# A change to a kernel

A Trainium2 kernel in raw Bass. Each change is traced through the code before it is run; then its result is given, and at the end why.

## The inputs

From the reference program:

~~~python
kernel_name = 'mk_gnn_preln_d4_gnn_r16_56ef97'
~~~

The reference program's inputs, by name, type and shape:

~~~text
x: float32 [3125, 128]
src: int32 [100000]
dst: int32 [100000]
edge_weight: float32 [100000]
L0_gnn_W_msg: float32 [2, 256, 256]
L0_gnn_b_msg: float32 [2, 256]
L0_gnn_W_ih: float32 [2, 384, 256]
L0_gnn_W_hh: float32 [2, 384, 128]
L0_gnn_b_ih: float32 [2, 384]
L0_gnn_b_hh: float32 [2, 384]
L1_gnn_W: float32 [128, 128]
L1_gnn_b: float32 [128]
L2_gnn_W_src: float32 [128, 128]
L2_gnn_b_src: float32 [128]
L2_gnn_W_dst: float32 [128, 128]
L2_gnn_b_dst: float32 [128]
L2_gnn_W_v: float32 [128, 128]
L2_gnn_b_v: float32 [128]
L3_gnn_W1: float32 [128, 128]
L3_gnn_b1: float32 [128]
L3_gnn_W_self: float32 [128, 128]
L3_gnn_W_neigh: float32 [128, 128]
L3_gnn_b_sage: float32 [128]
L3_gnn_W2: float32 [128, 128]
L3_gnn_b2: float32 [128]
~~~

## The kernel

This version passes the check below. Parts that the changes do not touch are left out, as marked.

~~~python
import concourse.bass as bass
from concourse import mybir
from contextlib import ExitStack
N = 3125
E = 100000
P = 128
F = 128
NBR = -(-N // P)
NB = 28
NG = NB // 4
TAIL = N - (NBR - 1) * P
TILE = 128
CT = 4
CE = CT * TILE
NC = 196
R = 4
# ... lines 17 to 19 left out
FULL = E // TILE
REST = E - FULL * TILE
# ... lines 22 to 25 left out
NT = -(-E // TILE)
NW = NT // 2
NCH = 7
CW = 512
MC = NCH * CW
X0 = N
PADC = MC - 1
ORDER = [6, 0, 1, 2, 3, 4, 5]
FIRST = [0, 1, 2, 3, 4, 5, 6]
AEV = [2, 1, 3, 4, 5, 6, 7]
GRP = [(b, min(4, NBR - b)) for b in range(0, NBR, 4)]
NQ = NCH * len(GRP)
NTL = NCH * NBR
# ... lines 39 to 46 stand in the diff
    ctx = ExitStack()
    with ctx:
        def sb(name, shape, dt=f32):
            return ctx.enter_context(nc.sbuf_tensor(name, shape, dt))
        def sem(name):
            return ctx.enter_context(nc.semaphore(name))
        def dram(name, shape, dt=f32):
            return nc.dram_tensor(name, shape, dt).ap()
        cut_d = dram("cut_d", (TR * TILE,), bf16)
        wsum_d = dram("wsum_d", (TR * TILE, 1))
        adj_d = dram("adj_d", (ADJ + NT * TILE, 2))
        cnt_d = dram("cnt_d", (NCH, P, NBR, CW), bf16)
        tab_sv = dram("tab_sv", (NBR * P, 2 * F))
        tab_d = dram("tab_d", (NBR * P, F))
        seg_d = dram("seg_d", (TR * TILE,), bf16)
        run_d = dram("run_d", (NC * CE + NB * P, F))
        run_z = run_d.rearrange("(p k e) f -> p k (e f)", p=P, e=7)
        frac_d = dram("frac_d", (NC * CE, 2 * F))
        X = sb("X", [P, NBR, F])
        AH = sb("AH", [P, NBR, 2 * F])
        A = AH[:, :, 0:F]
        H = AH[:, :, F:2 * F]
        V = sb("V", [P, NB, F])
# ... lines 70 to 84 left out
        dst_i, src_i, w_t, dst_f = (VT[:, k * TR:(k + 1) * TR].rearrange("p (b e) -> p b e", e=TILE) for k in range(4))
        dst_i, src_i = dst_i.bitcast(i32), src_i.bitcast(i32)
# ... lines 87 to 89 left out
        prev_i = sb("prev_i", [P, EB], i32)
        prev_f = sb("prev_f", [P, EB])
        zero = sb("zero", [P, TILE], bf16)
        masks = sb("masks", [P, 3, EB, TILE], bf16)
        keep_t, cut_t, seg_t = (masks[:, k, :, :] for k in range(3))
        onesb = sb("onesb", [P, TILE], bf16)
        identb = sb("identb", [P, P], bf16)
        nident = sb("nident", [P, P])
        tfirst_i = sb("tfirst_i", [P, EB], i32)
        head_i = sb("head_i", [P, NB], i32)
        nval = sb("nval", [P, NB])
        nval_i = sb("nval_i", [P, NB], i32)
# ... lines 102 to 104 left out
        gate_i = sb("gate_i", [1, 32], i32)
        cum = sb("cum", [P, NB])
        last_i = sb("last_i", [P, NB], i32)
# ... lines 108 to 114 left out
        rstd = sb("rstd", [P, NB])
        tails = HTx[0:1, 0:2 * TR].rearrange("p (u t) -> p u t", u=2)
        carry = HTx[0:1, 2 * TR:3 * TR + 1]
        cprev = sb("cprev", [P, EB])
        bmul = sb("bmul", [3, NBR * P])
        split3 = sb("split3", [P, NBR, F], bf16)
        iota_c = sb("iota_c", [P, CW])
        hd_i = sb("hd_i", [P, 4], i32)
        hd = sb("hd", [P, 4])
# ... lines 124 to 131 stand in the diff
        ST = sb("ST", [P, 2, CE])
        OSF = sb("OSF", [P, 2, CT, 2 * F])
        OS = OSF[:, :, :, 0:F]
        RB = sb("RB", [P, 2 * CE + 1])
        D01 = sb("D01", [P, 2, 2 * CE])
        GZ = VT[:, 0:R * CE].rearrange("p (s k f) -> p s k f", s=R, f=F)
        HM = VT[:, R * CE:(R + 2) * CE].rearrange("p (s e) -> p s e", s=2)
        DN = HT[:, 0:2 * CE].rearrange("p (s e) -> p s e", s=2)
# ... lines 140 to 142 left out
        big = G[:, :, :, :].rearrange("p a b c -> p (a b c)")
# ... lines 144 to 149 left out
        EV = big[:, 0:2 * 4 * 256].rearrange("p (s k c) -> p s k c", s=2, c=256)
        TF = M2[:, :, :, :].rearrange("p a b c -> p (a b c)")[:, 0:EB * F].rearrange("p (b f) -> p b f", f=F)
        vf = V[:, :, :].rearrange("p b c -> p (b c)")
        P_t = V[:, 0:EB, :]
        lead = V[:, EB:2 * EB, :]
        head_t = V[:, 2 * EB:3 * EB, :]
        S_t = V[:, 3 * EB:4 * EB, :]
        m2 = M2[:, :, :, :].rearrange("p a b c -> p (a b c)")
        src_f, first_t = (m2[:, k * TR:(k + 1) * TR].rearrange("p (b e) -> p b e", e=TILE) for k in range(2))
        src_n = src_e[:, :].bitcast(i32)
        halves = AH[:, :, :].bitcast(bf16)
# ... lines 161 to 169 stand in the diff
        degb = big[:, 0:NBR * P]
        dst_t, prev_t, col_t, tmp_t, sel = vf[:, 0:784], vf[:, 784:784 + 785], vf[:, 1570:1570 + 784], vf[:, 2356:2356 + 784], vf[:, 3140:3140 + P]
        pay = D01[:, :, :].rearrange("p a b -> p (a b)")[:, 0:4 * NW].rearrange("p (w k u) -> p w k u", k=2, u=2)
        mk = masks[:, :, :, :].rearrange("p a b c -> p (a b c)")
        xsp = mk[:, 0:3 * CW].rearrange("p (m k f) -> p m k f", m=3, f=F)
        xdr = mk[:, 3 * CW:4 * CW].rearrange("p (k f) -> p k f", f=F)
        xcol_i = ST[:, :, :].rearrange("p a b -> p (a b)")[:, 0:784].bitcast(i32)
        rb = RB[:, :]
        xcols, xdeg = rb[:, 0:CW], rb[:, CW:2 * CW]
        osf = OSF[:, :, :, :].rearrange("p a b c -> p (a b c)").bitcast(bf16)
        ring = [osf[:, 0:2048], osf[:, 2048:4096], ST[:, :, :].rearrange("p a b -> p (a b)").bitcast(bf16),
                mring[:, :, :].rearrange("p a b -> p (a b)")]
        PS = ctx.enter_context(nc.psum_tensor("PS", [P, 8, 512], f32))
# ... lines 183 to 262 left out
        gstaged = sem("gstaged")
        ggath = [sem(f"ggath{h}") for h in range(R)]
        zeroed = sem("zeroed")
        filled = sem("filled")
        runz = sem("runz")
        hdld = sem("hdld")
        prep2 = sem("prep2")
        keyed = sem("keyed")
        eqd = sem("eqd")
        ddm = sem("ddm")
        payd = sem("payd")
        dupd = sem("dupd")
        spr = sem("spr")
        tld = [sem(f"tld{k}") for k in range(4)]
        cvt = sem("cvt")
        tdone = sem("tdone")
        cnst = [sem(f"cnst{k}") for k in range(4)]
        cld = [sem(f"cld{k}") for k in range(4)]
        gdone = sem("gdone")
        acc = sem("acc")
        aev = sem("aev")
        xev = sem("xev")
        xtr = sem("xtr")
        xrd = sem("xrd")
        ohd = sem("ohd")
        hsr = sem("hsr")
        inv = sem("inv")
        scl = sem("scl")
        block = ctx.enter_context(nc.Block())
        SUM = [0, 1, 2, 4]
        BQ, B2 = 0, 384
        SZ = NBR * P * CW
        adj_v = adj_d[0:ADJ, :].rearrange("(j r c) u -> j r c u", j=NCH, c=CW)
# ... lines 296 to 306 stand in the diff
            for tile, name in ((src_i, "src"), (dst_i, "dst"), (w_t, "edge_weight")):
                nfull = FULL // P
                sp.dma_start(tile[:, 0:nfull, :], a[name][0:nfull * P * TILE].rearrange("(b p e) -> p b e", p=P, e=TILE)).then_inc(eld, 16)
                sp.dma_start(tile[0:FULL - nfull * P, nfull, :], a[name][nfull * P * TILE:FULL * TILE].rearrange("(p e) -> p e", e=TILE)).then_inc(eld, 16)
                sp.dma_start(tile[FULL - nfull * P:FULL - nfull * P + 1, nfull, 0:REST], a[name][FULL * TILE:E].rearrange("(o e) -> o e", o=1)).then_inc(eld, 16)
            def fill(j):
                sp.dma_start(adj_d[j * SZ:(j + 1) * SZ, :].rearrange("(p k c) u -> p k (c u)", p=P, c=CW),
                             rb[:, 0:2 * CW].unsqueeze(1).to_broadcast([P, NBR, 2 * CW])).then_inc(fsem[j], 16)
# ... lines 315 to 322 left out
            sp.dma_start(cut_d.rearrange("(b p e) -> p b e", p=P, e=TILE), cut_t).then_inc(maskst, 16)
            sp.wait_ge(segm, 1)
            sp.dma_start(seg_d.rearrange("(b p e) -> p b e", p=P, e=TILE), seg_t).then_inc(segst, 16)
            sp.wait_ge(wsumd, 1)
            sp.dma_start(wsum_d.rearrange("(b p e) o -> p b (e o)", p=P, e=TILE), S_t).then_inc(wsumst, 16)
            for k in range(4):
                sp.dma_start(run_z[:, k * 29:(k + 1) * 29, :], rb[:, 0:896].unsqueeze(1).to_broadcast([P, 29, 896])).then_inc(runz, 16)
            def adj_load(order, n):
                j, b = order[n // NBR], n % NBR
                sp.dma_start(adj[:, n % 4, :, :], adj_v[j, b * P:(b + 1) * P, :, :]).then_inc(tld[n % 4], 16)
            def cnt_load(q):
                j, (b0, nb) = ORDER[q // len(GRP)], GRP[q % len(GRP)]
                sp.dma_start(ring[q % 4][:, 0:nb * CW].rearrange("p (b c) -> p b c", c=CW), cnt_d[j, :, b0:b0 + nb, :]).then_inc(cld[q % 4], 16)
            def cnt_store(q):
                j, (b0, nb) = FIRST[q // len(GRP)], GRP[q % len(GRP)]
# ... lines 338 to 344 stand in the diff
                        j = FIRST[n // NBR]
                        sp.wait_ge(gdn, sp.value_load(gate_i[0:1, NSG + j:NSG + j + 1], min_val=1, max_val=NSG) if j < 6 else NSG)
                    if n >= 4:
                        sp.wait_ge(cvt, n - 3)
                    adj_load(FIRST, n)
                    while q < NQ and (q // len(GRP)) * NBR + sum(GRP[q % len(GRP)]) <= n - 3:
                        cnt_store(q)
                        q += 1
# ... lines 353 to 367 left out
            def att_pass():
                sp.wait_ge(segst, 16)
                def load(h, c):
                    at = bass.ds(c * CE, CE)
                    sp.dma_start(GZ[:, h, :, :], run_d[at, :].rearrange("(k e) f -> e k f", e=TILE)).then_inc(gld[h], 16)
                    sp.dma_start(mring[:, h, :], cut_d[at].partition_broadcast(P)).then_inc(gld[h], 16)
                    sp.dma_start(sring[:, h, :], seg_d[at].partition_broadcast(P)).then_inc(gld[h], 16)
                def store(q, c):
                    sp.wait_ge(ev, c + 1)
                    sp.dma_start(frac_d[bass.ds(c * CE, CE), :].rearrange("(k e) f -> e k f", e=TILE), OSF[:, q, :, :]).then_inc(odma[q], 16)
                for h in range(R):
                    load(h, h)
                def body(i, first, last):
                    for h in range(R):
                        c = i * R + h
                        if not last:
                            sp.wait_ge(dif, c + 1)
                            load(h, c + R)
                        if not (first and h < 2):
                            store(h % 2, c - 2)
                body(0, True, False)
                with nc.Fori(1, IT - 1, engines=(sp.engine,), head_slot={sp.engine: 0}) as i:
                    body(i, False, False)
                body(IT - 1, False, True)
# ... lines 392 to 403 left out
            at_tiles = run_d[0:NC * CE, :].rearrange("(t e) f -> t (e f)", e=TILE)[:, 0:F]
# ... lines 405 to 413 left out
            sp.dma_start(out[0:(NBR - 1) * P, :].rearrange("(j p) f -> p j f", p=P), X[:, 0:NBR - 1, :]).then_inc(zsem, 16)
            sp.dma_start(out[(NBR - 1) * P:N, :], X[0:TAIL, NBR - 1, :]).then_inc(zsem, 16)
            sp.wait_ge(zsem, 32)
        @block.gpsimd
        def _(pool):
# ... lines 419 to 422 left out
            pool.affine_select(out=nident[:, :], in_=nident[:, :], compare_op=ALU.not_equal, fill=-1.0, base=0,
                               pattern=[[-1, P]], channel_multiplier=1).then_inc(cst2, 1)
            pool.iota(nval_i[:, :], pattern=[[P, NB]], base=0, channel_multiplier=1).then_inc(cst, 1)
            pool.memset(sel, 0.0).then_inc(cst2, 1)
            pool.wait_ge(cst2, 3)
            pool.affine_select(out=sel, in_=sel, compare_op=ALU.not_equal, fill=1.0, base=1 - P,
                               pattern=[[0, P]], channel_multiplier=1).then_inc(cst2, 1)
            pool.iota(xcol_i.rearrange("p (w k) -> p w k", k=2), pattern=[[1, 392], [0, 2]], base=X0, channel_multiplier=0).then_inc(cst2, 1)
            pool.memset(tri[:, :], 1.0).then_inc(cst2, 1)
            pool.wait_ge(cst2, 6)
            pool.affine_select(out=tri[:, :], in_=tri[:, :], compare_op=ALU.is_gt, fill=0.0, base=0,
                               pattern=[[1, P]], channel_multiplier=-1).then_inc(cst2, 1)
            pool.iota(iota_c[:, :].bitcast(i32), pattern=[[1, CW]], base=0, channel_multiplier=0).then_inc(cst2, 1)
            pool.wait_ge(cst, 1)
            pool.affine_select(out=ident[:, :], in_=ident[:, :], compare_op=ALU.not_equal, fill=1.0, base=0,
                               pattern=[[-1, P]], channel_multiplier=1).then_inc(cst, 1)
            def rows_of(dest, table, idx, done):
                pool.indirect_dma_start(dest, None, table, bass.IndirectOffsetOnAxis(ap=idx, axis=0)).then_inc(done, 16)
            pool.iota(spare.bitcast(i32), pattern=[[TILE, NT]], base=ADJ, channel_multiplier=1).then_inc(spr, 1)
            def scatter():
                pool.wait_ge(gated, 1)
                for g in range(NSG):
# ... lines 445 to 451 stand in the diff
                        pool.wait_ge(sgr[(g - 1) % 2], 16 * 2 * GW * ((g - 1) // 2 + 1))
                        pool.sem_inc(gdn, 1)
                pool.wait_ge(sgr[(NSG - 1) % 2], 16 * 2 * GW * ((NSG - 1) // 2 + 1))
                pool.sem_inc(gdn, 1)
            def last_sums():
                pool.wait_ge(lasts, 1)
                pool.wait_ge(wsumst, 16)
                for j in range(NBR):
                    rows_of(wlast[:, j:j + 1], wsum_d, last_i[:, j:j + 1], wg)
            def att_pass():
                pool.wait_ge(mev, MEV_L2 + NG)
                for j in range(NBR):
                    pool.indirect_dma_start(run_d, bass.IndirectOffsetOnAxis(ap=head_i[:, j:j + 1], axis=0), V[:, j, :], None).then_inc(zsc, 16)
# ... lines 465 to 487 left out
        def _(pe):
            def turn4(bank, blocks):
                for k, b in enumerate(blocks):
                    last = nc.tensor.transpose(PS[:, bank, k * P:(k + 1) * P], b, ident[:, :])
# ... lines 492 to 509 left out
            pe.wait_ge(cst2, 4)
            pe.wait_ge(prep2, 1)
            nc.tensor.matmul(PS[:, 6, 0:512], sel, dst_t[:, 0:512], start=True, stop=True)
            nc.tensor.matmul(PS[:, 7, 0:272], sel, dst_t[:, 512:784], start=True, stop=True).then_inc(pst, 1)
            def merge(start, stop):
                def keys(w, r):
                    pe.wait_ge(kstd, w + 1)
                    if not (isinstance(w, int) and w < 2):
                        pe.wait_ge(eqd, w - 1)
# ... lines 519 to 540 stand in the diff
            pe.wait_ge(ldw, 16 * 23)
            for g in range(8):
                n = state["tr"]
                if n >= 2:
                    pe.wait_ge(tre, n - 1)
                turn4(4 + n % 2, [WN[:, b, :] for b in range(4 * g, min(4 * g + 4, NWB))]).then_inc(tr, 1)
                state["tr"] += 1
            pe.wait_ge(tre, state["tr"])
            for t in range(2):
# ... lines 550 to 564 left out
            pe.wait_ge(carryd, 1)
            for b in range(EB):
                last = nc.tensor.matmul(PS[:, 6, b:b + 1], carry[0:1, b * P:(b + 1) * P], ones[0:1, 0:1], start=True, stop=True)
            last.then_inc(pst, 1)
            pe.wait_ge(segm, 1)
            for b in range(EB):
                last = nc.tensor.transpose(PS[:, 4 + b // 4, (b % 4) * P:(b % 4 + 1) * P], head_t[:, b, :], ident[:, :])
            last.then_inc(pst, 1)
            pe.wait_ge(hsr, 1)
# ... lines 574 to 580 stand in the diff
                    if ci >= 2:
                        pe.wait_ge(aev0, ci - 1)
                    for b in range(NBR):
                        q = ci * len(GRP) + b // 4
                        pe.wait_ge(cvt, ci * NBR + b + 1)
                        rhs = ring[q % 4][:, (b % 4) * CW:(b % 4 + 1) * CW]
                        for k, h in enumerate((split1, split2, split3)):
                            nc.tensor.matmul(PS[:, s, :], h[:, b, :], rhs, start=b == 0 and k == 0, stop=b == NBR - 1 and k == 2, skip_group_check=True)
                        last = nc.tensor.matmul(PS[:, 2 + s, :], onesb[:, :], rhs, start=b == 0, stop=b == NBR - 1, skip_group_check=True)
# ... lines 590 to 611 left out
            def prefix():
                pe.wait_ge(degd, 1)
                nc.tensor.matmul(PS[:, 7, 0:NBR], tri[:, :], deg[:, 0:NBR], start=True, stop=True)
                nc.tensor.matmul(PS[:, 7, 32:32 + NBR], ones[:, :], deg[:, 0:NBR], start=True, stop=True).then_inc(pfx, 1)
            def dense_pass(d, tile, after):
                f = {"n": 0}
                def fold(bank, w):
# ... lines 619 to 622 left out
                    for k in range(4):
                        for m in range(3):
                            last = nc.tensor.matmul(PS[:, bank, 0:w], xsp[:, m, k, :], onehot[:, s, k, 0:w], start=False, stop=k == 3 and m == 2, skip_group_check=True)
                    last.then_inc(acc, 1)
                for ci, j in enumerate(ORDER):
                    bank = 6 if ci == 0 else 4 + ci % 2
                    if ci >= 3:
                        pe.wait_ge(aev, NCH * (d - 1) + AEV[ci - 2])
                    for b in range(NBR):
                        tile(ci, b, PS[:, bank, :])
# ... lines 633 to 635 left out
                    else:
                        fold(bank, CW)
# ... lines 638 to 658 left out
            def att_pass():
# ... lines 660 to 685 left out
                def body(i, first, final):
                    for h in range(R):
                        c, q = i * R + h, h % 2
                        if not (final and h == R - 1):
                            front(i + (h + 1) // R, (h + 1) % R, c + 1, first and h < 1)
                        pe.wait_ge(gfront, GF * c + 1)
                        if q == 0:
                            pe.wait_ge(carried, i * (R // 2) + h // 2 + 1)
                        if not (first and h < 2):
                            pe.wait_ge(gback, GB * (c - 2) + GB)
                        nc.tensor.matmul(PS[:, 4 + q, :], ident[:, :], RB[:, q * CE:(q + 1) * CE], start=True, stop=False)
                        nc.tensor.matmul(PS[:, 4 + q, :], nident[:, :], RB[:, q * CE + 1:(q + 1) * CE + 1], start=False, stop=False)
                        nc.tensor.matmul(PS[:, q, :], nident[:, :], RB[:, q * CE + 1:(q + 1) * CE + 1], start=False, stop=True, skip_group_check=True)
                        nc.tensor.matmul(PS[:, 4 + q, :], identb[:, :], mring[:, h, :], start=False, stop=True).then_inc(dif, 1)
                        if not (final and h == R - 1):
                            lift(1 - q, c + 1)
                            values((h + 1) % R, c + 1, first and h < 1)
                        if not (first and h < 2):
                            turn_back(q, c - 2, first)
# ... lines 705 to 707 left out
                body(0, True, False)
                with nc.Fori(1, IT - 1, engines=(pe.engine,), head_slot={pe.engine: 0}) as i:
                    body(i, False, False)
                body(IT - 1, False, True)
# ... lines 712 to 808 left out
        def _(act):
# ... lines 810 to 822 left out
            def take_agg(d, cols, raw, after):
                raw()
                nc.scalar.activation(xcols[:, 0:NW], PS[:, 6, X0 - 6 * CW:X0 - 6 * CW + NW], ACT.Copy).then_inc(xev, 1)
                for n, ci in enumerate([1, 0, 2, 3, 4, 5, 6]):
                    j, bank = ORDER[ci], 6 if ci == 0 else 4 + ci % 2
                    act.wait_ge(acc, NCH * (d - 1) + n + 1)
                    nc.scalar.activation(cols[:, j * CW:j * CW + KB(j) * P], PS[:, bank, 0:KB(j) * P], ACT.Copy).then_inc(aev, 1)
# ... lines 830 to 834 left out
            def att_pass():
# ... lines 836 to 847 left out
                def body(i, first, final):
                    for h in range(R):
                        c, q = i * R + h, h % 2
                        if not (final and h == R - 1):
                            fifth(1 - q, c + 1, first and h < 1)
                        act.wait_ge(dif, c + 1)
                        nc.scalar.activation(PS[:, 4 + q, :], PS[:, 4 + q, :], ACT.Exp)
                        if not (first and h < 2):
                            act.wait_ge(gback, GB * (c - 2) + GB)
                        nc.scalar.activation(D01[:, q, CE:2 * CE], PS[:, q, :], ACT.Exp).then_inc(gx, 1)
                        if first and h >= 2:
                            take_out(q, c - 2, None)
                        elif not first:
                            take_out(q, c - 2, i * 2 + h // 2 - 1)
                fifth(0, 0, True)
                body(0, True, False)
                with nc.Fori(1, IT - 1, engines=(act.engine,), head_slot={act.engine: 0}) as i:
                    body(i, False, False)
                body(IT - 1, False, True)
# ... lines 867 to 884 left out
            ends = a["dst"][0:(NW - 1) * WIN].rearrange("(w e) -> w e", e=WIN)
            for k, (p0, w0, n) in enumerate(((1, 0, 127), (0, 127, 128), (0, 255, 128), (0, 383, NW - 1 - 383))):
                act.dma_start(hd_i[p0:p0 + n, k:k + 1], ends[w0:w0 + n, WIN - 1:WIN], allow_slow_non_contiguous=True).then_inc(hdld, 16)
            ends = a["dst"][0:FULL * TILE].rearrange("(t e) -> t e", e=TILE)
            act.dma_start(prev_i[1:P, 0:1], ends[0:P - 1, TILE - 1:TILE], allow_slow_non_contiguous=True).then_inc(prevld, 16)
            act.dma_start(prev_i[:, 1:EB - 1], ends[P - 1:(EB - 1) * P - 1, TILE - 1:TILE].rearrange("(b p) o -> p (b o)", p=P), allow_slow_non_contiguous=True).then_inc(prevld, 16)
            act.dma_start(prev_i[0:FULL - (EB - 1) * P + 1, EB - 1:EB], ends[(EB - 1) * P - 1:FULL, TILE - 1:TILE], allow_slow_non_contiguous=True).then_inc(prevld, 16)
            act.wait_ge(cleared, 8)
            for t in range(2):
                act.dma_start(bgate[1:2, t, 0:384], a["L0_gnn_b_ih"][t:t + 1, :]).then_inc(ldb, 16)
                act.dma_start(bgate[2:3, t, 0:256], a["L0_gnn_b_hh"][t:t + 1, 0:256]).then_inc(ldb, 16)
                act.dma_start(bgate[2:3, t, 384:512], a["L0_gnn_b_hh"][t:t + 1, 256:384]).then_inc(ldb, 16)
            act.dma_start(X[:, 0:NBR - 1, :], a["x"][0:(NBR - 1) * P, :].rearrange("(j p) f -> p j f", p=P)).then_inc(xld, 16)
            act.dma_start(X[0:TAIL, NBR - 1, :], a["x"][(NBR - 1) * P:N, :]).then_inc(xld, 16)
# ... lines 899 to 910 stand in the diff
            take([wt[:, g * 512:min((g + 1) * 512, NWB * P)] for g in range(8)])
            act.wait_ge(ldb, 96)
            for t in range(2):
                act.wait_ge(pwt, t + 1)
                for half in range(2):
                    nc.scalar.activation(US[:, t, half, :], PS[:, 6 + half, 0:384], ACT.Copy)
                nc.scalar.activation(bgate[0:1, t, 0:384], PS[0:1, 4, 0:384], ACT.Copy).then_inc(cg, 1)
            ln_sqrt(1)
            take(groups(HT))
            merge(WA, NW)
            def first_pass():
                for ci, j in enumerate(FIRST):
                    s = ci % 2
                    act.wait_ge(gdone, (ci + 1) * len(GRP))
                    if ci == NCH - 1:
                        nc.scalar.activation(xcols[:, 0:NW], PS[:, s, X0 - 6 * CW:X0 - 6 * CW + NW], ACT.Copy)
                        nc.scalar.activation(xdeg[:, 0:NW], PS[:, 2 + s, X0 - 6 * CW:X0 - 6 * CW + NW], ACT.Copy).then_inc(xev, 1)
# ... lines 928 to 995 left out
        def _(dve):
            chain = {"n": 0}
            def step(ins):
                chain["n"] += 1
                ins.then_inc(nstep, 1)
                dve.wait_ge(nstep, chain["n"])
# ... lines 1002 to 1009 left out
            v.memset(X[:, NBR - 1:NBR, :], 0.0).then_inc(cleared, 4)
            v.memset(bmul[:, :], 1.0)
            v.memset(onesb[:, :], 1.0)
            v.memset(zero[:, :], 0.0)
            v.memset(deg[:, :], 0.0)
            v.memset(wlast[:, :], 0.0)
            step(v.memset(prev_t[:, 0:1], -1.0))
            dve.wait_ge(cst2, 8)
            step(v.tensor_copy(iota_c[:, :], iota_c[:, :].bitcast(i32)))
            step(v.tensor_copy(col_t, xcol_i))
            step(v.tensor_copy(nval[:, :], nval_i[:, :]))
            dve.wait_ge(spr, 1)
            step(v.tensor_copy(spare, spare.bitcast(i32)))
            dve.wait_ge(eld, 16 * 9)
            v.tensor_copy(dst_f[:, :, :], dst_i[:, :, :]).then_inc(dstd, 1)
            v.tensor_copy(src_f, src_i[:, :, :]).then_inc(srcd, 1)
            dve.wait_ge(cst, 4)
            dve.wait_ge(pst, 3)
            pv = PS[:, :, :].rearrange("p b c -> p (b c)")
            v.tensor_copy(dst_t, pv[:, 2048:2048 + 784]).then_inc(prep2, 1)
            v.tensor_copy(src_e[:, :], pv[:, 0:TR])
            step(v.tensor_copy(w_e[:, :], pv[:, 1024:1024 + TR]))
            step(v.tensor_tensor(col_t, col_t, dst_t, ALU.subtract))
            step(v.tensor_copy(wsp[:, :, 0], w_e[:, 0:NT]))
            step(v.tensor_tensor(w_e[:, 0:NT], w_e[:, 0:NT], wsp[:, :, 0], ALU.subtract))
# ... lines 1035 to 1040 stand in the diff
            step(v.tensor_tensor(pairs(tmp_t), pairs(dst_t), pairs(prev_t[:, 0:784])[:, :, 0:1].to_broadcast([P, 392, 2]), ALU.is_equal))
            step(v.tensor_tensor(col_t, col_t, tmp_t, ALU.mult))
            step(v.tensor_tensor(col_t, col_t, dst_t, ALU.add))
            step(v.tensor_scalar(col_t, col_t, float(PADC), None, ALU.min))
            step(v.tensor_copy(tmp_t.bitcast(i32), col_t))
            step(v.tensor_scalar(tmp_t.bitcast(i32), tmp_t.bitcast(i32), 9, None, ALU.logical_shift_right))
# ... lines 1047 to 1052 stand in the diff
            step(v.tensor_copy(gate_i[:, 0:NSG], lasts_t))
            step(v.tensor_scalar(gate_i[:, 0:NSG], gate_i[:, 0:NSG], 9, None, ALU.logical_shift_right))
            step(v.tensor_copy(gate_f[:, 0:NSG], gate_i[:, 0:NSG]))
            step(v.tensor_scalar(gate_f[:, 0:NSG], gate_f[:, 0:NSG], 2.0, float(NCH), ALU.add, ALU.min))
            step(v.tensor_copy(gate_i[:, 0:NSG], gate_f[:, 0:NSG]))
            for j in range(6):
                step(v.tensor_scalar(gate_f[:, 0:NSG], firsts, float((j + 1) * CW), 0.0, ALU.is_lt, ALU.add, accum_out=gate_f[:, NSG + j:NSG + j + 1]))
            step(v.tensor_scalar(gate_f[:, NSG:NSG + 6], gate_f[:, NSG:NSG + 6], 1.0, None, ALU.max))
            v.tensor_copy(gate_i[:, NSG:NSG + 6], gate_f[:, NSG:NSG + 6]).then_inc(gated, 1)
            def bc(t):
                return t[:, 0:NBR].unsqueeze(2).to_broadcast([P, NBR, F])
            def layernorm(n):
                x, c, h = X[:, 0:NBR, :], A[:, 0:NBR, :], H[:, 0:NBR, :]
                step(v.tensor_reduce(mean[:, 0:NBR], x, AX.X, ALU.add))
                step(v.tensor_scalar(mean[:, 0:NBR], mean[:, 0:NBR], 1.0 / F, None, ALU.mult))
                step(v.tensor_tensor(c, x, bc(mean), ALU.subtract))
                step(v.tensor_tensor(h, c, c, ALU.mult))
                step(v.tensor_reduce(tmpn[:, 0:NBR], h, AX.X, ALU.add))
                v.tensor_scalar(tmpn[:, 0:NBR], tmpn[:, 0:NBR], 1.0 / F, EPS, ALU.mult, ALU.add).then_inc(lnv, 1)
                dve.wait_ge(lns, n)
                step(v.reciprocal(rstd[:, 0:NBR], rstd[:, 0:NBR]))
                v.scalar_tensor_tensor(h, c, 0.0, bc(rstd), ALU.max, ALU.mult).then_inc(h_ready, 1)
            def merge(start, stop):
                def equal(w, r):
                    s = r % 2
                    dve.wait_ge(keyed, w + 1)
# ... lines 1079 to 1101 stand in the diff
            dve.wait_ge(prevld, 48)
            step(v.tensor_copy(prev_f[:, :], prev_i[:, :]))
            v.tensor_tensor(keep_t[:, :, 1:TILE], dst_f[:, :, 1:TILE], dst_f[:, :, 0:TILE - 1], ALU.is_equal)
            step(v.tensor_tensor(keep_t[:, :, 0], dst_f[:, :, 0], prev_f[:, :], ALU.is_equal))
            v.tensor_scalar(cut_t, keep_t, BIG, -BIG, ALU.mult, ALU.add).then_inc(cutd, 1)
            for b in range(EB):
                v.tensor_tensor_scan(P_t[:, b, :], keep_t[:, b, :], w_t[:, b, :], 0.0, ALU.mult, ALU.add)
                last = v.tensor_tensor_scan(lead[:, b, :], keep_t[:, b, :], zero[:, :], 1.0, ALU.mult, ALU.add)
            last.then_inc(tailsd, 1)
            step(v.tensor_scalar(prev_f[:, :], dst_f[:, :, 0], float(NBR * P - 1), None, ALU.min))
            step(v.tensor_copy(tfirst_i[:, :], prev_f[:, :]))
            step(v.tensor_scalar(src_f, keep_t, -1.0, 1.0, ALU.mult, ALU.add))
            step(v.memset(src_f[:, :, 0], 0.0))
            for b in range(EB):
                step(v.tensor_tensor_scan(first_t[:, b, :], onesb[:, :], src_f[:, b, :], 0.0, ALU.mult, ALU.add))
            step(v.tensor_copy(seg_t, first_t))
            step(v.memset(src_f[:, :, 0], 1.0))
            step(v.scalar_tensor_tensor(head_t, first_t, 1.0, src_f, ALU.add, ALU.mult))
            v.tensor_scalar(head_t, head_t, -1.0, None, ALU.add).then_inc(segm, 1)
# ... lines 1121 to 1124 left out
            v.tensor_tensor_scan(carry[:, 1:TR + 1], tails[:, 1, :], tails[:, 0, :], 0.0, ALU.mult, ALU.add).then_inc(carryd, 1)
            dve.wait_ge(pst, 6)
            step(v.tensor_copy(cprev[:, :], PS[:, 6, 0:EB]))
            for b in range(EB):
                last = v.scalar_tensor_tensor(S_t[:, b, :], lead[:, b, :], cprev[:, b:b + 1], P_t[:, b, :], ALU.mult, ALU.add)
# ... lines 1130 to 1132 left out
            for j in range(NCH):
                v.tensor_scalar(hdj[:, j, :], hd[:, :], float(-j * CW), None, ALU.add)
# ... lines 1135 to 1144 left out
            def split(h, scratch):
                step(v.tensor_copy(split1, h))
                step(v.tensor_tensor(scratch, h, split1, ALU.subtract))
                step(v.tensor_copy(split2, scratch))
                step(v.tensor_tensor(split3[:, :, :], scratch, split2, ALU.subtract))
                dve.sem_inc(hsr, 1)
            def hots(s, j):
                for k in range(4):
                    last = v.tensor_scalar(onehot[:, s, k, :], iota_c[:, :], hdj[:, j, k:k + 1], None, ALU.is_equal)
                last.then_inc(ohd, 1)
            def split_extras(d, bank):
                dve.wait_ge(xtr, d + 1)
                x = [xsp[:, m, :, :].rearrange("p k f -> p (k f)") for m in range(3)]
                step(v.tensor_copy(x[0], PS[:, bank, :]))
                step(v.tensor_tensor(xcols, PS[:, bank, :], x[0], ALU.subtract))
                step(v.tensor_copy(x[1], xcols))
                v.tensor_tensor(x[2], xcols, x[1], ALU.subtract).then_inc(xrd, 1)
            def first_pass():
# ... lines 1163 to 1167 left out
                for n in range(NCH + 1):
# ... lines 1169 to 1172 left out
                    if n >= 1:
# ... lines 1174 to 1177 left out
                        v.tensor_tensor(AT[:, c], AT[:, c], PS[:, 4 + s, 0:KB(j) * P], ALU.add)
                        step(v.tensor_tensor(degb[:, c], VT[:, c], PS[:, 6 + s, 0:KB(j) * P], ALU.add))
                        v.tensor_tensor(VT[:, c], degb[:, c], HT[:, c], ALU.mult).then_inc(fadd, 1)
# ... lines 1181 to 1184 left out
            def places():
# ... lines 1186 to 1188 left out
                step(v.tensor_tensor_scan(offs[:, r_], ones[:, r_], cum[:, r_], 0.0, ALU.mult, ALU.add))
                step(v.tensor_tensor(offs[:, r_], offs[:, r_], cum[:, r_], ALU.subtract))
                step(v.tensor_tensor(cum[:, r_], offs[:, r_], PS[:, 7, 0:NBR], ALU.add))
                step(v.tensor_tensor(trow[:, r_], cum[:, r_], deg[:, r_], ALU.add))
                step(v.tensor_scalar(trow[:, r_], trow[:, r_], -1.0, 0.0, ALU.add, ALU.max))
                v.tensor_copy(last_i[:, r_], trow[:, r_]).then_inc(lasts, 1)
                dve.wait_ge(lasts, 1)
                step(v.tensor_scalar(trow[:, r_], nval[:, r_], float(NC * CE), None, ALU.add))
                step(v.tensor_tensor(cum[:, r_], cum[:, r_], trow[:, r_], ALU.subtract))
                step(v.tensor_tensor(cum[:, r_], cum[:, r_], has[:, r_], ALU.mult))
                step(v.tensor_tensor(cum[:, r_], cum[:, r_], trow[:, r_], ALU.add))
# ... lines 1200 to 1202 left out
                step(v.tensor_tensor(invdeg[:, :], invdeg[:, :], has[:, :], ALU.mult))
# ... lines 1204 to 1229 left out
            def att_pass():
# ... lines 1231 to 1238 left out
                def heads(i, h, c):
                    dve.wait_ge(gld[h], 48 * i + 48)
                    v.tensor_tensor(HM[:, h % 2, :].rearrange("p (k e) -> p k e", e=TILE),
                                    sring[:, h, :].rearrange("p (k e) -> p k e", e=TILE),
                                    head_e[:, bass.ds(c * CT, CT)].unsqueeze(2).to_broadcast([P, CT, TILE]),
                                    ALU.is_equal).then_inc(hm, 1)
                def weighted(h, c):
# ... lines 1246 to 1248 left out
                    v.tensor_tensor(NV[:, q, :], D01[:, q, CE:2 * CE], PS[:, 6 + q, :], ALU.mult).then_inc(gback, 1)
                def denominator(h, c, young, chunk0):
# ... lines 1251 to 1255 left out
                    v.tensor_tensor_scan(DN[:, q, :], PS[:, 4 + q, :], D01[:, q, CE:2 * CE], DN[:, 1 - q, CE - 1:CE], ALU.mult, ALU.add).then_inc(gback, 1)
                def numerator(h, c):
                    q = h % 2
                    dve.wait_ge(gback, GB * c + 1)
                    v.tensor_tensor_scan(ST[:, q, :], PS[:, 4 + q, :], NV[:, q, :], ST[:, 1 - q, CE - 1:CE], ALU.mult, ALU.add).then_inc(gback, 1)
                def body(i, first, final):
                    for h in range(R):
                        c, q, hb = i * R + h, h % 2, (h - 1) % R
                        has_back = not (first and h < 1)
                        dve.wait_ge(leaky, c + 1)
                        e0 = q * CE
                        if q == 0:
                            if not (first and h == 0):
                                dve.wait_ge(dif, c)
                            v.tensor_copy(RB[:, 0:1], RB[:, 2 * CE:2 * CE + 1]).then_inc(carried, 1)
                            dve.wait_ge(carried, i * (R // 2) + h // 2 + 1)
                        v.tensor_tensor_scan(RB[:, e0 + 1:e0 + CE + 1], mring[:, h, :], PS[:, q, :], RB[:, e0:e0 + 1], ALU.add, ALU.max).then_inc(gfront, 1)
                        if has_back:
                            weighted(hb, c - 1)
                        if has_back:
                            denominator(hb, c - 1, first and h < 3, first and h < 2)
                        if not (final and h >= 2):
                            heads(i + (h + 2) // R, (h + 2) % R, c + 2)
                        if has_back:
                            numerator(hb, c - 1)
                heads(0, 0, 0)
                heads(0, 1, 1)
                body(0, True, False)
                with nc.Fori(1, IT - 1, engines=(dve.engine,), head_slot={dve.engine: 0}) as i:
                    body(i, False, False)
                body(IT - 1, False, True)
# ... lines 1287 to 1295 left out
            merge(WA, NW)
            for r in range(2):
                if r:
# ... lines 1299 to 1301 left out
                    v.tensor_tensor(VT[:, 0:NBR * P], degb, HT[:, 0:NBR * P], ALU.mult).then_inc(vtd, 1)
                def gates(g):
# ... lines 1304 to 1309 left out
                    step(v.tensor_tensor(cd, rgate.rearrange("p (k c) -> p k c", c=P)[:, 0:KB(g), :], PS[:, 0:KB(g), 384:512], ALU.mult))
                    v.tensor_tensor(cd, cd, PS[:, 0:KB(g), 256:384], ALU.add).then_inc(gdve, 1)
                    dve.wait_ge(gact, 2 * n + 2)
                    step(v.tensor_tensor(tn, tn, H[:, kk, :], ALU.subtract))
                    step(v.tensor_tensor(tn, tn, oz, ALU.mult))
                    step(v.tensor_tensor(tn, tn, has[:, kk].unsqueeze(2).to_broadcast([P, KB(g), F]), ALU.mult))
                    v.tensor_tensor(H[:, kk, :], H[:, kk, :], tn, ALU.add).then_inc(gdve, 1)
# ... lines 1317 to 1328 left out
            step(v.tensor_tensor(wlast[:, :], wlast[:, :], has[:, :], ALU.mult))
            step(v.tensor_scalar(wlast[:, :], wlast[:, :], 1.0, None, ALU.add))
# ... lines 1331 to 1334 left out
            step(v.tensor_tensor(dis[:, :], dis[:, :], wlast[:, :], ALU.mult))
            step(v.tensor_tensor(X[:, 0:NBR, :], X[:, 0:NBR, :], H[:, 0:NBR, :], ALU.add))
# ... lines 1337 to 1341 left out
            step(v.tensor_tensor(A[:, r_, :], A[:, r_, :], V[:, r_, :], ALU.add))
            step(v.tensor_tensor(A[:, r_, :], A[:, r_, :], bc(dis), ALU.mult))
            step(v.tensor_tensor(A[:, r_, :], A[:, r_, :], b1bc[:, :].unsqueeze(1).to_broadcast([P, NBR, F]), ALU.add))
            step(v.tensor_tensor(X[:, r_, :], X[:, r_, :], A[:, r_, :], ALU.add))
# ... lines 1346 to 1350 left out
            step(v.tensor_tensor(A[:, r_, :], A[:, r_, :], H[:, r_, :], ALU.mult))
            step(v.tensor_tensor(A[:, r_, :], A[:, r_, :], bc(has), ALU.mult))
            step(v.tensor_tensor(X[:, r_, :], X[:, r_, :], A[:, r_, :], ALU.add))
# ... lines 1354 to 1357 left out
            def scale(g):
# ... lines 1359 to 1362 left out
                v.tensor_tensor(AT[:, c], AT[:, c], PS[:, n % 2, 0:KB(g) * P], ALU.mult).then_inc(scl, 1)
# ... lines 1364 to 1366 left out
            v.tensor_tensor(X[:, r_, :], X[:, r_, :], H[:, r_, :], ALU.add).then_inc(osem, 1)
# ... lines 1368 to 1392 left out
~~~

## The check

Each version is built for the chip and then run in the instruction-level simulator with its race detector on. The run must end, and the outputs must be finite and agree with the reference within bounds. A version can fail by a data race, a semaphore race, a deadlock, NaN or inf, wrong values, a read of memory that it has not written, or a refusal by the build. The simulator fills memory that was never written with NaN and refuses most reads of bytes that still belong to an earlier tile. The race detector takes semaphore waits and drains, with what follows from them, as order. Queue order serves between TensorE's matmuls and transposes, except in the row-tile case below; on another engine it does not order a compute instruction's write after an earlier compute instruction's read, whatever the distance. It also counts as data races, when nothing orders them, two engines on one PSUM bank and 32-partition quadrant, reads included; two matmuls from different row tiles of one tiling mode into one bank and quadrant; and two Pool instructions in which different Q7 cores both read or both write the same 16 partitions, the cores being counted from each operand's start partition. A wait on an engine's compute instruction covers its earlier compute instructions. Most reads of SBUF or PSUM bytes last written under another tensor's name are refused, padding included.

## Change 1, to the kernel above

~~~diff
--- before.py
+++ after.py
@@ -39,8 +39,10 @@
 ADJ = NBR * P * MC
 GW = 17
 NSG = NW // GW
-WA = 132
+WA = 136
 KR = 4
+TW = 2 * KR
+NPAY = -(-NW // KR)
 def build(nc, a, out):
     f32, bf16, i32 = mybir.dt.float32, mybir.dt.bfloat16, mybir.dt.int32
     ALU, ACT, AX = mybir.AluOpType, mybir.ActivationFunctionType, mybir.AxisListType
@@ -124,8 +126,8 @@
         hdj = sb("hdj", [P, NCH, 4])
         place = sb("place", [P, NW, 2], i32)
         kst = sb("kst", [P, KR, 2])
-        wst = sb("wst", [P, KR, 2, 4], bf16)
-        dup = sb("dup", [P, 2, 2])
+        wst = sb("wst", [P, KR, 2, 5], bf16)
+        dup = sb("dup", [P, 2, KR])
         tri = sb("tri", [P, P])
         G = sb("G", [P, R, CT, 2 * F])
         mring = sb("mring", [P, R, CE], bf16)
@@ -161,9 +163,8 @@
         split1, split2 = halves[:, :, 0:F], halves[:, :, F:2 * F]
         off_f = big[:, 0:NT]
         spare = big[:, 784:784 + NT]
-        wsp = big[:, 1568:1568 + 2 * NT].bitcast(bf16).rearrange("p (t c) -> p t c", c=4)
-        eqs = big[:, 3136:3136 + 512].bitcast(bf16).rearrange("p (s k e) -> p s k e", s=2, k=2)
-        eqt = big[:, 3648:3648 + 256].bitcast(bf16).rearrange("p (s k e) -> p s k e", s=2, k=2)
+        wsp = big[:, 1568:1568 + 1960].bitcast(bf16)[:, 0:5 * NT].rearrange("p (t c) -> p t c", c=5)
+        eqs = big[:, 3528:3528 + 512].bitcast(bf16).rearrange("p (s k e) -> p s k e", s=2, k=2)
         adj = big[:, 0:4 * 2 * CW].rearrange("p (s c u) -> p s c u", s=4, u=2)
         resid = big[:, 0:NBR * F].rearrange("p (b f) -> p b f", f=F)
         onehot = m2.bitcast(bf16).rearrange("p (s k c) -> p s k c", s=2, c=CW)
@@ -296,11 +297,11 @@
         def KB(g):
             return min(4, NBR - 4 * g)
         def over(eng, start, stop, body):
-            last = stop - (stop - start) % KR if (stop - start) % KR else stop - KR
-            body(start, KR, True)
-            with nc.Fori(start // KR + 1, last // KR, engines=(eng.engine,), head_slot={eng.engine: 0}) as i:
-                body(i * KR, KR, True)
-            body(last, stop - last, False)
+            last = (stop - 1) // TW
+            body(start // TW, TW, True)
+            with nc.Fori(start // TW + 1, last, engines=(eng.engine,), head_slot={eng.engine: 0}) as i:
+                body(i, TW, True)
+            body(last, stop - last * TW, False)
         @block.sync
         def _(sp):
             sp.wait_ge(cleared, 4)
@@ -338,7 +339,7 @@
                 sp.wait_ge(cvt, (q // len(GRP)) * NBR + b0 + nb)
                 sp.dma_start(cnt_d[j, :, b0:b0 + nb, :], ring[q % 4][:, 0:nb * CW].rearrange("p (b c) -> p b c", c=CW)).then_inc(cnst[q % 4], 16)
             def unzip_pass():
-                sp.wait_ge(payd, NW)
+                sp.wait_ge(payd, NPAY)
                 q = 0
                 for n in range(NTL):
                     if n % NBR == 0:
@@ -445,7 +446,8 @@
                     pool.wait_ge(filled, pool.value_load(gate_i[0:1, g:g + 1], min_val=1, max_val=NCH))
                     pool.sem_inc(opened, 1)
                     for w in range(g * GW, (g + 1) * GW):
-                        pool.wait_ge(payd, w + 1)
+                        if w % KR == 0 or w == g * GW:
+                            pool.wait_ge(payd, w // KR + 1)
                         for k in range(2):
                             pool.indirect_dma_start(adj_d, bass.IndirectOffsetOnAxis(ap=place[:, w, k:k + 1], axis=0), pay[:, w, k, :], None).then_inc(sgr[g % 2], 16)
                     if g >= 1:
@@ -519,22 +521,21 @@
                     for k in range(2):
                         last = nc.tensor.matmul(PS[:, r % 2, k * P:(k + 1) * P], kst[:, r, k:k + 1].to_broadcast([P, P]), ident[:, :], start=True, stop=True)
                     last.then_inc(keyed, 1)
-                def sums(w, r):
-                    s = r % 2
+                def sums(u, w, r):
+                    s, bank = r % 2, 2 + r // KR
                     pe.wait_ge(eqd, w + 1)
-                    if not (isinstance(w, int) and w < 2):
-                        pe.wait_ge(payd, w - 1)
+                    if r % KR == 0 and not (isinstance(u, int) and u < 1):
+                        pe.wait_ge(payd, u * 2 + r // KR - 1)
                     for k in range(2):
+                        c = (r % KR) * 10 + k * 5
                         for m in range(2):
-                            nc.tensor.matmul(PS[:, 2 + s, k * 4:(k + 1) * 4], eqs[:, s, m, k * P:(k + 1) * P], wst[:, r, m, :], start=m == 0, stop=m == 1)
-                    nc.tensor.matmul(PS[:, 2 + s, 8:9], eqt[:, s, 0, :], wst[:, r, 0, 3:4], start=True, stop=True)
-                    nc.tensor.matmul(PS[:, 2 + s, 9:10], eqs[:, s, 0, P:2 * P], wst[:, r, 0, 3:4], start=True, stop=False)
-                    nc.tensor.matmul(PS[:, 2 + s, 9:10], eqt[:, s, 1, :], wst[:, r, 0, 3:4], start=False, stop=True).then_inc(ddm, 1)
-                def body(w0, count, follow):
+                            last = nc.tensor.matmul(PS[:, bank, c:c + 5], eqs[:, s, m, k * P:(k + 1) * P], wst[:, r % KR, m, :], start=m == 0, stop=m == 1)
+                    last.then_inc(ddm, 1)
+                def body(u, count, follow):
                     for r in range(count):
                         if follow or r + 1 < count:
-                            keys(w0 + r + 1, (r + 1) % KR)
-                        sums(w0 + r, r)
+                            keys(u * TW + r + 1, (r + 1) % KR)
+                        sums(u, u * TW + r, r)
                 keys(start, 0)
                 over(pe, start, stop, body)
             merge(0, WA)
@@ -574,7 +575,7 @@
             turn_nodes(lambda b: H[:, b, :])
             merge(WA, NW)
             def first_pass():
-                pe.wait_ge(payd, NW)
+                pe.wait_ge(payd, NPAY)
                 pe.wait_ge(tre, state["tr"])
                 for ci in range(NCH):
                     s = ci % 2
@@ -899,12 +900,12 @@
             def merge(start, stop):
                 def stage(w, r):
                     if not (isinstance(w, int) and w < KR):
-                        act.wait_ge(payd, w - KR + 1)
+                        act.wait_ge(ddm, w - KR + 1)
                     nc.scalar.activation(kst[:, r, :], off_f[:, bass.ds(2 * w, 2)], ACT.Copy)
                     nc.scalar.activation(wst[:, r, :, :], wsp[:, bass.ds(2 * w, 2), :], ACT.Copy).then_inc(kstd, 1)
-                def body(w0, count, follow):
+                def body(u, count, follow):
                     for r in range(count):
-                        stage(w0 + r, r)
+                        stage(u * TW + r, r % KR)
                 over(act, start, stop, body)
             act.wait_ge(prep2, 2)
             merge(0, WA)
@@ -1035,6 +1036,8 @@
             step(v.tensor_copy(wsp[:, :, 1], w_e[:, 0:NT]))
             v.tensor_tensor(wsp[:, :, 2], w_e[:, 0:NT], wsp[:, :, 1], ALU.subtract)
             v.memset(wsp[:, :, 3], 1.0)
+            v.memset(wsp[:, 0:NT:2, 4], 1.0)
+            v.memset(wsp[:, 1:NT:2, 4], 0.0)
             dve.wait_ge(pst, 4)
             step(v.tensor_copy(prev_t[:, 1:785], pv[:, 3072:3072 + 784]))
             pairs = lambda t: t.rearrange("p (w k) -> p w k", k=2)
@@ -1047,6 +1050,7 @@
             step(v.tensor_copy(tmp_t, tmp_t.bitcast(i32)))
             step(v.scalar_tensor_tensor(col_t, tmp_t, float((NBR * P - 1) * CW), col_t, ALU.mult, ALU.add))
             step(v.scalar_tensor_tensor(off_f, src_e[:, 0:NT], float(CW), col_t[:, 0:NT], ALU.mult, ALU.add))
+            v.tensor_copy(place[:, :, 0], off_f.rearrange("p (w k) -> p w k", k=2)[:, :, 0])
             v.tensor_tensor(spare, spare, off_f, ALU.subtract).then_inc(prep2, 1)
             firsts = dst_t[0:1, 0:2 * GW * NSG].rearrange("p (g t) -> p g t", t=2 * GW)[:, :, 0]
             lasts_t = prev_t[0:1, 1:1 + 2 * GW * NSG].rearrange("p (g t) -> p g t", t=2 * GW)[:, :, 2 * GW - 1]
@@ -1079,23 +1083,23 @@
                     if not (isinstance(w, int) and w < 2):
                         dve.wait_ge(ddm, w - 1)
                     for m in range(2):
-                        v.scalar_tensor_tensor(eqt[:, s, m, :], PS[:, s, m * P:(m + 1) * P], kst[:, r, m:m + 1], tri[:, :], ALU.is_equal, ALU.mult)
                         last = v.tensor_scalar(eqs[:, s, m, :], PS[:, s, 0:WIN], kst[:, r, m:m + 1], None, ALU.is_equal)
                     last.then_inc(eqd, 1)
-                def payload(w, r):
-                    s = r % 2
-                    dve.wait_ge(ddm, w + 1)
-                    sums = PS[:, 2 + s, 0:8].rearrange("p (k c) -> p k c", c=4)
-                    v.scalar_tensor_tensor(dup[:, s, :], PS[:, 2 + s, 8:10], 1.0, spare[:, bass.ds(2 * w, 2)], ALU.min, ALU.mult).then_inc(dupd, 1)
-                    v.tensor_reduce(pay[:, bass.ds(w, 1), :, 0].rearrange("p w k -> p (w k)"), sums[:, :, 0:3], AX.X, ALU.add)
-                    v.tensor_copy(pay[:, bass.ds(w, 1), :, 1].rearrange("p w k -> p (w k)"), sums[:, :, 3])
-                    dve.wait_ge(dupd, w + 1)
-                    v.tensor_tensor(place[:, bass.ds(w, 1), :].rearrange("p w k -> p (w k)"), dup[:, s, :], kst[:, r, :], ALU.add).then_inc(payd, 1)
-                def body(w0, count, follow):
+                def payload(n, b, count):
+                    dve.wait_ge(ddm, n * KR + count)
+                    sums = PS[:, 2 + b, 0:count * 10].rearrange("p (w k c) -> p w k c", k=2, c=5)
+                    ws = bass.ds(n * KR, count)
+                    v.scalar_tensor_tensor(dup[:, b, 0:count], sums[:, :, 1, 4], 1.0, spare.rearrange("p (w k) -> p w k", k=2)[:, ws, 1], ALU.min, ALU.mult).then_inc(dupd, 1)
+                    v.tensor_reduce(pay[:, ws, :, 0].rearrange("p w k -> p (w k)"), sums[:, :, :, 0:3].rearrange("p w k c -> p (w k) c"), AX.X, ALU.add)
+                    v.tensor_copy(pay[:, ws, :, 1].rearrange("p w k -> p (w k)"), sums[:, :, :, 3].rearrange("p w k -> p (w k)"))
+                    dve.wait_ge(dupd, n + 1)
+                    v.tensor_tensor(place[:, ws, 1], dup[:, b, 0:count], off_f.rearrange("p (w k) -> p w k", k=2)[:, ws, 1], ALU.add).then_inc(payd, 1)
+                def body(u, count, follow):
                     for r in range(count):
                         if follow or r + 1 < count:
-                            equal(w0 + r + 1, (r + 1) % KR)
-                        payload(w0 + r, r)
+                            equal(u * TW + r + 1, (r + 1) % KR)
+                        if r % KR == KR - 1 or r == count - 1:
+                            payload(u * 2 + r // KR, r // KR, r % KR + 1)
                 equal(start, 0)
                 over(dve, start, stop, body)
             merge(0, WA)
~~~

### Trace

1. The diff, in order.
- Constants: `WA` 132→136, `TW` = 8, `NPAY` = -(-391//4) = 98.
- SBUF: `wst` last dim 4→5, `dup` becomes [P, 2, 4].
- Views of `big`: `wsp` at 1568, 5 columns; `eqs` moves to 3528; `eqt` goes.
- `over`: trips of 8 windows, indexed by `u`.
- SP and PE: waits `payd >= NPAY`. Pool: `payd >= w // KR + 1`.
- PE `sums`: bank 2 + r//4, columns (r%4)*10 + k*5.
- ACT `stage`: waits `ddm` in place of `payd`.
- DVE prep: column 4 of `wsp`, and `place[:, :, 0]`. DVE merge: `equal` without `eqt`, `payload` once per 4 windows.

2. Constants. FULL = 781, REST = 32, NT = 782, NW = 391, NSG = 23. `merge(0, 136)`: last = 135//8 = 16, so trips are u = 0, Fori 1..15, then u = 16 with count 136-128 = 8. `merge(136, 391)`: u = 17, Fori 18..47, then u = 48 with count 391-384 = 7. All windows are visited once. Payloads number 34 in the first merge and 62 + 2 in the second, 98 in all, which equals `NPAY`.

3. Views in `big` (G is 4*4*256 = 4096 floats). `off_f` 0..781, `spare` 784..1565, `wsp` 1568..3527 (3920 bf16, 3910 used), `eqs` 3528..4039. They are disjoint and inside. The later `adj` view covers all of it, but `adj_load` follows `sp.wait_ge(payd, NPAY)`. Payload 97 waits `ddm >= 391`, so all reads of `eqs` and `wst` are done, and ACT's reads of `wsp` precede through `kstd`, `keyed` and `eqd`. DVE's reads of `off_f` and `spare` end by the last `payd`. Lines 144 to 149 are left out, so whether another name sits above 3904 cannot be told from the print.

4. Is column 4 written before it is read? `v.memset(wsp[:, 0:NT:2, 4], 1.0)` and its odd partner precede the `spare` subtraction that raises `prep2` to 2. ACT waits `prep2 >= 2` before `merge`, and a wait on that DVE instruction covers earlier ones. Columns 0..3 are written before as well. Closed.

5. `place[:, :, 0]` copies `off_f` after a `step`, so the read is ordered. Pool reads `place` only after `payd`, incremented later on DVE. The keys are integers below 2^24 (ADJ = 25*128*3584 = 11,468,800), so fp32 to int32 is exact. Spare targets reach 11,468,800 + 100,095, also exact.

6. PE `sums`, first trips. u = 0, r = 0..3: bank 2, columns 0..39; r = 4..7: bank 3, with no `payd` wait. u = 1, r = 0: `payd >= 1`, payload 0, which read bank 2. u = 1, r = 4: `payd >= 2`. u = 17, r = 0: `payd >= 33`, payload 32, bank 2. u = 48, r = 4: `payd >= 96`, payload 95, bank 3. Does DVE ever read a bank PE is writing? Payload n waits `ddm >= 4n + count`, after which PE writes the other bank until payload n is done. No collision.

7. Accumulation bits. Each group is m = 0 with start, then m = 1 at once, same columns. The next group's start clears bits over the bank. The Trainium skill's PSUM page says only the bits are cleared and data stays, so the finished 5-column sums survive for DVE. No two groups are open together in the bank. `keys` writes banks 0 and 1. Closed.

8. ACT slot reuse: `stage(w)` waits `ddm >= w - 3`, so `sums(w-4)` has finished reading `wst[:, r]`. Who else reads `kst[:, r]`? PE's `keys(w-4)`, earlier on PE, and DVE's `equal(w-4)`, which PE awaited by `eqd >= w - 3`. `payload` used to read `kst`; it now reads `off_f`. With `r % KR`, window and slot agree since 8 and 136 are multiples of 4. Closed by the move to `off_f`.

9. `eqs[:, s]` is rewritten by `equal(w)` after `ddm >= w - 1`, covering `sums(w-2)`. PS bank s is rewritten by `keys(w)` after `eqd >= w - 1`. Parities hold, as 8 is even.

10. `dup[:, b, 0:count]`: does anything order payload n's write after payload n-2's read on DVE? Queue order would not serve. Payload n waits `ddm >= 4n + count`; PE's window 4n waited `payd >= n - 1`, attached to the `place` add of payload n-2. Closed. The read of `dup` after its write is closed by `dve.wait_ge(dupd, n + 1)`; one increment per payload gives that count.

11. Shapes. `PS[:, 2+b, 0:count*10]` splits into (w, 2, 5); `sums[:, :, 1, 4]` is [P, count], matching `spare...[:, ws, 1]` and `dup`. The reduce input merges (w k) at strides 10 and 5 into step 5, output strides 4 and 2 into step 2. Each DVE instruction has at most one PSUM tensor. Last: n = 97, count = 3, windows 388..390, `ddm >= 391`. `pay` holds 1564 of 2048 floats. Legal. `wst` rows now start at 2-byte-aligned addresses; the SBUF page allows any multiple of the element size.

12. Deadlock. DVE at payload n has issued `equal` up to 4n + 4. PE needs `eqd >= 4n + 3` for `keys(4n+4)` and `eqd >= 4n + 4` for `sums(4n+3)`; both are available. `equal(4n+4)` needs `keyed >= 4n + 5` and `ddm >= 4n + 3`, from PE work issued before `sums(4n+3)`. `keys(4n+4)` needs `kstd >= 4n + 5`, that is `ddm >= 4n + 1`; PE has already done `sums(4n+2)`. The new first `sums` of group n needs payload n-2, long past. In the last trip `follow` is False on all three, so no key is awaited for window 391. No cycle.

13. Pool. Window w lies in payload w//4, awaited as w//4 + 1. For g = 1, w = 17: `payd >= 5`, payload 4 covering 16..19. w = 20 waits 6. w = 390 is covered by the wait of 98 at w = 388. Closed.

14. Meaning. Old code sent every repeated key but the first to `spare`. Now tile 0 always writes to its key, and tile 1 goes to `spare` when column 4 is positive: ones in the even tile and zeros in the odd one count exactly matches in tile 0. So the k = 0 and k = 1 DMAs never name the same row. Within one tile, equal keys now repeat inside one indirect DMA. The DMA page warns that indices must be unique and that one writer's data lands. Do the writers differ? Equal keys give identical columns of `eqs`, hence identical sums over both tiles for weight parts and count, so whichever lands has the same two floats. It is a plain write, not an accumulate. Values hold.

15. Padding of the last tile: 96 rows may share keys and now write the same row many times with the same payload; the set of adjacency rows named is as before. Across windows, the extra column X0 + w keeps keys apart, and 3125 + 390 < 3583.

16. Weighing. No ordering, count, shape or value fault is found. The riskiest access is the repeated row inside one scatter; it closes because `eqs` columns for equal keys are identical, making payloads identical, unless the detector objects to one DMA overlapping itself. The next risk is the unseen part of `big`. The forecast is a pass.

Verdict before the run: it passes the check (chance of passing: 84 in 100).

### Result

The version passed the check. It also gave the right result on a Trainium2 chip.

## Why change 1 passed

A near version failed with a data race:

~~~text
RaceCondition: Single-core race (core 0)
WRITE(adj_d) without proper synchronization with prior op WRITE(adj_d) that updates sgr1 to 80, but this WRITE only waited on sgr1 >= 0. Both are SDMA packets (numbered per (queue, engine) ring, over the whole run, in the order their producers registered them): prior is packet #38 on SWDGE queue 0 (qPoolDynamic) engine 12; current is packet #39 on SWDGE queue 0 (qPoolDynamic) engine 1: different SDMA engines of one queue, and nothing but a waited semaphore orders packets across engines. Remedy: wait the earlier DMA's semaphore before issuing the later one, or keep every packet of one destinati [cut]
[cut]
~~~

From that version to this one (the hunks that bear on the fault; 2 others are left out):

~~~diff
--- before.py
+++ after.py
@@ -57,5 +57,5 @@
         cut_d = dram("cut_d", (TR * TILE,), bf16)
         wsum_d = dram("wsum_d", (TR * TILE, 1))
-        adj_d = dram("adj_d", (ADJ, 2))
+        adj_d = dram("adj_d", (ADJ + NT * TILE, 2))
         cnt_d = dram("cnt_d", (NCH, P, NBR, CW), bf16)
         tab_sv = dram("tab_sv", (NBR * P, 2 * F))
@@ -127,5 +127,6 @@
         place = sb("place", [P, NW, 2], i32)
         kst = sb("kst", [P, KR, 2])
-        wst = sb("wst", [P, KR, 2, 4], bf16)
+        wst = sb("wst", [P, KR, 2, 5], bf16)
+        dup = sb("dup", [P, 2, KR])
         tri = sb("tri", [P, P])
         G = sb("G", [P, R, CT, 2 * F])
@@ -162,6 +163,7 @@
         split1, split2 = halves[:, :, 0:F], halves[:, :, F:2 * F]
         off_f = big[:, 0:NT]
-        wsp = big[:, 1568:1568 + 2 * NT].bitcast(bf16).rearrange("p (t c) -> p t c", c=4)
-        eqs = big[:, 3136:3136 + 512].bitcast(bf16).rearrange("p (s k e) -> p s k e", s=2, k=2)
+        spare = big[:, 784:784 + NT]
+        wsp = big[:, 1568:1568 + 1960].bitcast(bf16)[:, 0:5 * NT].rearrange("p (t c) -> p t c", c=5)
+        eqs = big[:, 3528:3528 + 512].bitcast(bf16).rearrange("p (s k e) -> p s k e", s=2, k=2)
         adj = big[:, 0:4 * 2 * CW].rearrange("p (s c u) -> p s c u", s=4, u=2)
         resid = big[:, 0:NBR * F].rearrange("p (b f) -> p b f", f=F)
@@ -436,4 +440,5 @@
             def rows_of(dest, table, idx, done):
                 pool.indirect_dma_start(dest, None, table, bass.IndirectOffsetOnAxis(ap=idx, axis=0)).then_inc(done, 16)
+            pool.iota(spare.bitcast(i32), pattern=[[TILE, NT]], base=ADJ, channel_multiplier=1).then_inc(spr, 1)
             def scatter():
                 pool.wait_ge(gated, 1)
@@ -523,7 +528,7 @@
                         pe.wait_ge(payd, u * 2 + r // KR - 1)
                     for k in range(2):
-                        c = (r % KR) * 8 + k * 4
+                        c = (r % KR) * 10 + k * 5
                         for m in range(2):
-                            last = nc.tensor.matmul(PS[:, bank, c:c + 4], eqs[:, s, m, k * P:(k + 1) * P], wst[:, r % KR, m, :], start=m == 0, stop=m == 1)
+                            last = nc.tensor.matmul(PS[:, bank, c:c + 5], eqs[:, s, m, k * P:(k + 1) * P], wst[:, r % KR, m, :], start=m == 0, stop=m == 1)
                     last.then_inc(ddm, 1)
                 def body(u, count, follow):
@@ -1015,4 +1020,6 @@
             step(v.tensor_copy(col_t, xcol_i))
             step(v.tensor_copy(nval[:, :], nval_i[:, :]))
+            dve.wait_ge(spr, 1)
+            step(v.tensor_copy(spare, spare.bitcast(i32)))
             dve.wait_ge(eld, 16 * 9)
             v.tensor_copy(dst_f[:, :, :], dst_i[:, :, :]).then_inc(dstd, 1)
@@ -1030,4 +1037,6 @@
             v.tensor_tensor(wsp[:, :, 2], w_e[:, 0:NT], wsp[:, :, 1], ALU.subtract)
             v.memset(wsp[:, :, 3], 1.0)
+            v.memset(wsp[:, 0:NT:2, 4], 1.0)
+            v.memset(wsp[:, 1:NT:2, 4], 0.0)
             dve.wait_ge(pst, 4)
             step(v.tensor_copy(prev_t[:, 1:785], pv[:, 3072:3072 + 784]))
@@ -1042,5 +1051,6 @@
             step(v.scalar_tensor_tensor(col_t, tmp_t, float((NBR * P - 1) * CW), col_t, ALU.mult, ALU.add))
             step(v.scalar_tensor_tensor(off_f, src_e[:, 0:NT], float(CW), col_t[:, 0:NT], ALU.mult, ALU.add))
-            v.tensor_copy(place[:, :, :].rearrange("p w k -> p (w k)"), off_f).then_inc(prep2, 1)
+            v.tensor_copy(place[:, :, 0], off_f.rearrange("p (w k) -> p w k", k=2)[:, :, 0])
+            v.tensor_tensor(spare, spare, off_f, ALU.subtract).then_inc(prep2, 1)
             firsts = dst_t[0:1, 0:2 * GW * NSG].rearrange("p (g t) -> p g t", t=2 * GW)[:, :, 0]
             lasts_t = prev_t[0:1, 1:1 + 2 * GW * NSG].rearrange("p (g t) -> p g t", t=2 * GW)[:, :, 2 * GW - 1]
@@ -1076,10 +1086,13 @@
                         last = v.tensor_scalar(eqs[:, s, m, :], PS[:, s, 0:WIN], kst[:, r, m:m + 1], None, ALU.is_equal)
                     last.then_inc(eqd, 1)
-                def payload(n, bank, count):
+                def payload(n, b, count):
                     dve.wait_ge(ddm, n * KR + count)
-                    sums = PS[:, bank, 0:count * 8].rearrange("p (k c) -> p k c", c=4)
-                    to = pay[:, bass.ds(n * KR, count), :, :]
-                    v.tensor_reduce(to[:, :, :, 0].rearrange("p w k -> p (w k)"), sums[:, :, 0:3], AX.X, ALU.add)
-                    v.tensor_copy(to[:, :, :, 1].rearrange("p w k -> p (w k)"), sums[:, :, 3]).then_inc(payd, 1)
+                    sums = PS[:, 2 + b, 0:count * 10].rearrange("p (w k c) -> p w k c", k=2, c=5)
+                    ws = bass.ds(n * KR, count)
+                    v.scalar_tensor_tensor(dup[:, b, 0:count], sums[:, :, 1, 4], 1.0, spare.rearrange("p (w k) -> p w k", k=2)[:, ws, 1], ALU.min, ALU.mult).then_inc(dupd, 1)
+                    v.tensor_reduce(pay[:, ws, :, 0].rearrange("p w k -> p (w k)"), sums[:, :, :, 0:3].rearrange("p w k c -> p (w k) c"), AX.X, ALU.add)
+                    v.tensor_copy(pay[:, ws, :, 1].rearrange("p w k -> p (w k)"), sums[:, :, :, 3].rearrange("p w k -> p (w k)"))
+                    dve.wait_ge(dupd, n + 1)
+                    v.tensor_tensor(place[:, ws, 1], dup[:, b, 0:count], off_f.rearrange("p (w k) -> p w k", k=2)[:, ws, 1], ALU.add).then_inc(payd, 1)
                 def body(u, count, follow):
                     for r in range(count):
~~~

The change drops `eqt`, so equal keys inside one tile now share a row of `adj_d`. Only the clash between a window's two scatters is still removed.

The k = 0 and k = 1 DMAs of a window go out with no wait between them. The Trainium skill's DMA page says nothing orders DMAs across the 16 engines, so they must never name the same row. Column 4 of `wsp` is 1.0 for even tiles and 0.0 for odd ones, so `sums[:, :, 1, 4]` counts a tile 1 key's matches in tile 0. The last `place[:, ws, 1]` add then moves a matched key to its own row at `ADJ` or above.

The near version copied all of `off_f` into `place` and had no spare rows. Its message fits window 19: group 1 starts at w = 17, and sgr1 = 80 is its fifth DMA, w = 19, k = 0. Group 0 issued 34 DMAs, so with packets counted from 0, one per DMA on each ring, #38 fits that DMA and #39 is likely w = 19, k = 1. The wait "sgr1 >= 0" is no wait.

Repeats within one DMA remain. The DMA page says one writer's data lands. Equal keys have equal `eqs` columns, so they carry identical sums over both tiles, and either writer is right. The simulator accepted this, and the chip run gave the right result.

The trace in hindsight. The forecast was right. Step 14 decided it: "the k = 0 and k = 1 DMAs never name the same row", together with identical payloads for equal keys. Steps 3 and 15 leaned on parts not printed: other names in `big` above 3904, and the contents of the 96 padding rows. The pass shows that neither breaks this run. It also settles step 16's doubt: the detector does not object here to one scatter repeating a row. The near message confirms that the pair of DMAs in one window was the live hazard.

To carry over. When deduplication before indirect scatters is weakened, check separately that scatters in flight together name disjoint rows, and that rows repeated inside one plain-write scatter carry identical data.
